# A change to a kernel

A Trainium2 kernel in raw Bass. Each change is traced through the code before it is run; then its result is given, and at the end why.

## The inputs

From the reference program:

~~~python
kernel_name = 'mk_dlrm_tower_d1_rec_r8_f6beb6'
~~~

The reference program's inputs, by name, type and shape:

~~~text
dense_ctx: float32 [2048, 16]
ids: int32 [2048, 40]
tbl_0: float32 [1250, 32]
tbl_1: float32 [1250, 32]
tbl_2: float32 [1000, 32]
tbl_3: float32 [1000, 32]
tbl_4: float32 [125000, 32]
tbl_5: float32 [125000, 32]
tbl_6: float32 [1250, 32]
tbl_7: float32 [12500, 32]
tbl_8: float32 [12500, 32]
tbl_9: float32 [125000, 32]
tbl_10: float32 [1000, 32]
tbl_11: float32 [1000, 32]
tbl_12: float32 [125000, 32]
tbl_13: float32 [1250, 32]
tbl_14: float32 [1000, 32]
tbl_15: float32 [1250, 32]
tbl_16: float32 [12500, 32]
tbl_17: float32 [1000, 32]
tbl_18: float32 [1250, 32]
tbl_19: float32 [1000, 32]
tbl_20: float32 [12500, 32]
tbl_21: float32 [1000, 32]
tbl_22: float32 [12500, 32]
tbl_23: float32 [1250, 32]
tbl_24: float32 [1000, 32]
tbl_25: float32 [12500, 32]
tbl_26: float32 [12500, 32]
tbl_27: float32 [1000, 32]
tbl_28: float32 [125000, 32]
tbl_29: float32 [12500, 32]
tbl_30: float32 [1000, 32]
tbl_31: float32 [1000, 32]
tbl_32: float32 [12500, 32]
tbl_33: float32 [12500, 32]
tbl_34: float32 [1000, 32]
tbl_35: float32 [1000, 32]
tbl_36: float32 [1250, 32]
tbl_37: float32 [125000, 32]
tbl_38: float32 [12500, 32]
tbl_39: float32 [12500, 32]
W_top1: float32 [32, 512]
b_top1: float32 [512]
W_top2: float32 [512, 256]
b_top2: float32 [256]
W_top3: float32 [256, 1]
L0_rec_W: float32 [780, 32, 32]
L0_rec_dense_w: float32 [780, 16]
L0_rec_dense_b: float32 [16]
L0_rec_gamma: float32 [16]
L0_rec_beta: float32 [16]
~~~

## The kernel

This version passes the check below. Lines that stand in the diff are not repeated here, as marked.

~~~python
import concourse.bass as bass
from concourse import mybir
from contextlib import ExitStack
F32 = mybir.dt.float32
F32R = mybir.dt.float32r
I32 = mybir.dt.int32
ALU = mybir.AluOpType
ACT = mybir.ActivationFunctionType
P = 128
# ... lines 10 to 86 stand in the diff
    H1, H2 = w2.shape
    M1, M2 = H1 // P, H2 // P
    C = w1.shape[0]
    assert BLOCKS >= 4 and BLOCKS % 2 == 0 and M1 == 4 and M2 == 2
    with ExitStack() as ctx:
        def sb(name, shape, dt=F32):
            return ctx.enter_context(nc.sbuf_tensor(name, shape, dt))
# ... lines 94 to 119 stand in the diff
        a2 = a1[:, 0:M2, :]
        y_sb = sb("y_sb", [1, BS])
# ... lines 122 to 133 stand in the diff
        dense_in = sem("dense_in")
        params_in = sem("params_in")
        ids_in = [sem(f"ids_in{s}") for s in range(2)]
        context_in = [sem(f"context_in{s}") for s in range(2)]
        gathered = [sem(f"gathered{g}") for g in range(GROUPS)]
        high_weights = sem("high_weights")
        low_weights = sem("low_weights")
        constants = sem("constants")
# ... lines 142 to 162 stand in the diff
                self.k, self.half, self.parity, self.first, self.last = k, half, parity, first, last
            def before(self):
                return Step(self.k - 1, self.half - (1 - self.parity), 1 - self.parity)
            def after(self):
                return Step(self.k + 1, self.half + self.parity, 1 - self.parity)
        def each_block(engine, emit):
            emit(Step(0, 0, 0, first=True))
            with engine.Fori(0, BLOCKS // 2 - 1) as i:
                emit(Step(2 * i + 1, i, 1))
                emit(Step(2 * i + 2, i + 1, 0))
            emit(Step(BLOCKS - 1, BLOCKS // 2 - 1, 1, last=True))
        ACT_STEPS = 9
        NORM_STEPS = 3
        @block.sync
        def _(sp):
            for piece in range(PIECES):
                s = piece % STAGES
                if piece >= STAGES:
                    sp.wait_ge(high_weights, piece - STAGES + 1)
                    sp.wait_ge(low_weights, piece - STAGES + 1)
                for copy in range(2):
                    sp.dma_start(staging[s][copy * E:(copy + 1) * E, :],
                                 w_units[:, piece * PIECE:(piece + 1) * PIECE]).then_inc(weights_in[s], 16)
        @block.gpsimd
        def _(pool):
            pool.memset(identity[:], 0.0).then_inc(constants, 1)
# ... lines 189 to 237 stand in the diff
                act.dma_start(ids_sb[:, b.parity, :, :],
                              ids[bass.ds(b.k * BS, BS), :].rearrange("(t p) f -> p t f", p=P)
                              ).then_inc(ids_in[b.parity], 16)
            def load_context(b):
                act.dma_start(z_cat[D:C, b.parity, :], ctx_t[:, bass.ds(b.k * BS, BS)]
# ... lines 243 to 255 stand in the diff
            act.dma_start(b1_sb[:, :], b1).then_inc(params_in, 16)
            act.dma_start(b2_sb[:, :], b2).then_inc(params_in, 16)
            def split_high(b, g):
                act.wait_ge(gathered[g], BT * GROUP * 16 * (b.k + 1))
                if not b.first or g >= XS_RING:
# ... lines 261 to 274 stand in the diff
                        last = act.activation(slot[half * 64:(half + 1) * 64, :, odd, :],
# ... lines 276 to 293 stand in the diff
                    act.activation(sq_sb[:, :], mlp_ps[0:D, 0, :], ACT.Square).then_inc(mlp_act, 1)
                    act.activation(hc_sb[:, :], mlp_ps[0:D, 0, :], ACT.Copy).then_inc(mlp_act, 1)
                elif stage == "variance":
                    act.activation(std_sb[:, :], mlp_ps[0:D, 0, :], ACT.Sqrt, bias=eps_sb[:, :]
                                   ).then_inc(mlp_act, 1)
                elif stage in ("up_low", "up_high"):
                    for m in range(2):
                        c = 2 * (stage == "up_high") + m
                        act.activation(a1[:, c, :], mlp_ps[:, m, :], ACT.Relu, bias=b1_sb[:, c:c + 1]
                                       ).then_inc(mlp_act, 1)
                elif stage == "middle_3":
                    for m in range(2):
                        last = act.activation(a2[:, m, :], mlp_ps[:, m, :], ACT.Relu,
                                              bias=b2_sb[:, m:m + 1])
                    last.then_inc(mlp_act, 1)
                elif stage == "out":
                    act.activation(y_sb[:, :], mlp_ps[0:1, 0, :], ACT.Copy).then_inc(mlp_act, 1)
                    act.wait_ge(mlp_act, done + ACT_STEPS)
                    act.dma_start(out[bass.ds(b.k * BS, BS), :].rearrange("b o -> o b"), y_sb[:, :]
# ... lines 313 to 360 stand in the diff
                dve.wait_ge(high_weights, piece + 1)
# ... lines 362 to 404 stand in the diff
                dve.wait_ge(normed, NORM_STEPS * b.k + 1)
                dve.tensor_tensor(rstd_sb[:, :], hc_sb[:, :], rstd_sb[:, :], ALU.mult).then_inc(normed, 1)
                dve.wait_ge(normed, NORM_STEPS * b.k + 2)
                dve.tensor_scalar(z_cat[0:D, b.parity, :], rstd_sb[:, :], gamma_sb[:, :], beta_sb[:, :],
# ... lines 409 to 428 stand in the diff
                if not b.first or g >= 1:
                    pe.wait_ge(movers_ready, seq)
                for pair in range(2):
                    for t in range(BT):
                        last = pe.matmul(
                            mover_ps[:, pair, t * P:(t + 1) * P],
                            x_split[:, g % XS_RING, t, 2 * pair:2 * pair + 2, :, :].rearrange("p f h e -> p (f h e)"),
                            identity_r[:, :], start=True, stop=True)
# ... lines 437 to 485 stand in the diff
                if stage == "center":
                    pe.wait_ge(h_copied, b.k + 1)
                elif stage == "variance":
                    pe.wait_ge(mlp_act, done + 2)
            def mlp(b, stage):
                done = ACT_STEPS * b.k
                if stage == "center":
                    last = pe.matmul(mlp_ps[0:D, 0, :], centering[:, :], h_sb[:, :], start=True, stop=True)
                elif stage == "variance":
                    last = pe.matmul(mlp_ps[0:D, 0, :], averaging[:, :], sq_sb[:, :], start=True, stop=True)
                elif stage in ("up_low", "up_high"):
                    if stage == "up_low":
                        pe.wait_ge(mlp_act, done + 3)
                        pe.wait_ge(normed, NORM_STEPS * (b.k + 1))
                        pe.wait_ge(context_in[b.parity], 16 * (b.half + 1))
                    else:
                        pe.wait_ge(mlp_act, done + 5)
                    for m in range(2):
                        c = 2 * (stage == "up_high") + m
                        last = pe.matmul(mlp_ps[:, m, :], w1_sb[:, c * P:(c + 1) * P], z_cat[:, b.parity, :],
                                         start=True, stop=True)
                elif stage != "out":
                    quarter = int(stage[-1])
                    if quarter == 0:
                        pe.wait_ge(mlp_act, done + 7)
                    m = quarter // 2
                    for c in range(quarter % 2 * 2, quarter % 2 * 2 + 2):
                        last = pe.matmul(mlp_ps[:, m, :], w2_sb[:, c, m * P:(m + 1) * P], a1[:, c, :],
                                         start=(c == 0), stop=(c == M1 - 1))
                else:
                    pe.wait_ge(mlp_act, done + 8)
                    for c in range(M2):
# ... lines 518 to 552 stand in the diff
    import numpy as np
    pair = {}
    for i in range(FIELDS):
# ... lines 556 to 577 stand in the diff
def kernel(**inputs):
# ... lines 579 to 590 stand in the diff
    arrays = {name: np.ascontiguousarray(a) for name, a in arrays.items()}
    nc = bacc.Bacc("TRN2", target_bir_lowering=False, num_devices=1)
    aps = {name: nc.dram_tensor(f"in_{name}", a.shape, mybir.dt.from_np(a.dtype), kind="ExternalInput").ap()
           for name, a in arrays.items()}
    out = nc.dram_tensor("out", (arrays["ids"].shape[0], 1), F32, kind="ExternalOutput").ap()
    tables = [aps.pop(f"tbl_{f}") for f in range(FIELDS)]
    interaction_tower(nc, tables=tables, out=out, **aps)
    result = run_bass_kernel_spmd(nc, [{f"in_{name}": a for name, a in arrays.items()}], core_ids=[0])
    return result.results[0]["out"]
~~~

## The check

Each version is built for the chip and then run in the instruction-level simulator with its race detector on. The run must end, and the outputs must be finite and agree with the reference within bounds. A version can fail by a data race, a semaphore race, a deadlock, NaN or inf, wrong values, a read of memory that it has not written, or a refusal by the build. The simulator fills memory that was never written with NaN and refuses most reads of bytes that still belong to an earlier tile.

## Change 1, to the kernel above

~~~diff
--- before.py
+++ after.py
@@ -10,77 +10,54 @@
 FIELDS = 40
 E = 32
 GROUP = 4
-OCTET = 8
 GROUPS = FIELDS // GROUP
-OCTETS = FIELDS // OCTET
 D = 16
+QUADS = 4
 LN_EPS = 1e-3
 BS = 256
 BT = BS // P
-def units_of(j):
-    octet, r = divmod(j, OCTET)
-    own = [] if r == 0 else [("S", octet)] if r <= GROUP else [("D", octet)]
-    return [("D", o) for o in range(octet)] + own
-SIZE = {"S": 1, "D": 2}
 def plan():
-    tiles, left = [], []
-    for j in range(FIELDS):
-        work = units_of(j)
-        while len(work) >= 2:
-            tiles.append([(j, *w) for w in work[:2]])
-            work = work[2:]
-        if work and left and left[0][1:] != (*work[0],):
-            tiles.append(left)
-            left = []
-        left += [(j, *w) for w in work]
-        full = 2 if j < GROUP + 1 or left and left[0][1] == "D" else 4
-        if left and (len(left) == full or j in (OCTET - 1, OCTET)):
-            tiles.append(left)
-            left = []
-    return tiles + [left] * bool(left)
+    tiles = []
+    for g in range(GROUPS):
+        left = []
+        for j in range(GROUP * g, GROUP * (g + 1)):
+            n = g + (j > GROUP * g)
+            tiles += [[(j, w, TILE_UNITS)] for w in range(0, n - n % TILE_UNITS, TILE_UNITS)]
+            if n % TILE_UNITS:
+                seg = (j, n - n % TILE_UNITS, n % TILE_UNITS)
+                if left and (left[-1][1:] != seg[1:] or (len(left) + 1) * seg[2] > TILE_UNITS):
+                    tiles.append(left)
+                    left = []
+                left = left + [seg]
+        tiles += [left] * bool(left)
+    return tiles
+TILE_UNITS = 4
 TILES = plan()
 NT = len(TILES)
-TILE_UNITS = 4
 RING = 3
-assert NT % 2 == 1 and NT % RING == 0
-STEP_OF = [max(seg[0] for seg in tile) for tile in TILES]
-assert STEP_OF == sorted(STEP_OF)
-TILES_BEFORE = [sum(t < j for t in STEP_OF) for j in range(FIELDS + 1)]
-GROUP_USED = [1 + max(i for i, tile in enumerate(TILES) if any(seg[0] // GROUP == g for seg in tile))
-              for g in range(GROUPS)]
-DIRECT_FROM, DIRECT_EVERY = 28, 8
-def doubles_in(i):
-    return sum(kind == "D" for _, kind, _ in TILES[i])
-def is_added(i):
-    return doubles_in(i) > 0 and not (i >= DIRECT_FROM and i % DIRECT_EVERY == 0)
-SUMS_BEFORE = [sum(is_added(i) for i in range(n)) for n in range(NT + 1)]
-NSUM = SUMS_BEFORE[NT]
-SEGMENTS = [seg for tile in TILES for seg in tile]
-UNIT_AT, SEGMENT_AT = {}, {}
-for seg in SEGMENTS:
-    UNIT_AT[seg] = sum(SIZE[other[1]] for other in SEGMENT_AT)
-    SEGMENT_AT[seg] = len(SEGMENT_AT)
-UNITS = sum(SIZE[seg[1]] for seg in SEGMENTS)
-SINGLE_AT = {seg: n for n, seg in enumerate(seg for seg in SEGMENTS if seg[1] == "S")}
-DOUBLE_AT = {seg: n for n, seg in enumerate(seg for seg in SEGMENTS if seg[1] == "D")}
-SINGLES, DOUBLES = len(SINGLE_AT), len(DOUBLE_AT)
-WINDOW_UNITS = 3 * OCTETS
-def window_at(kind, octet):
-    return 3 * octet + (kind == "D")
+assert NT % 2 == 0 and NT % RING == 0
+TILES_BEFORE = [sum(tile[0][0] < GROUP * g for tile in TILES) for g in range(GROUPS + 1)]
+GROUP_OF = [tile[0][0] // GROUP for tile in TILES]
+UNITS_IN = [sum(seg[2] for seg in tile) for tile in TILES]
+UNITS_BEFORE = [sum(UNITS_IN[:i]) for i in range(NT + 1)]
+UNITS = UNITS_BEFORE[NT]
 PIECES = 21
 PIECE = UNITS // PIECES * P
 assert UNITS % PIECES == 0
-FRONT_AT = [38, 0, 5] + [GROUP * g - 3 for g in range(3, GROUPS)]
-SPLIT_FIRST = {3: 8, 4: 12, 5: 16, 6: 20, 7: 24, 8: 28, 9: 31}
-SPLIT_FIRST_NEXT = {0: 35, 1: 37, 2: 38, 3: 39}
-SPLIT = {4: 3, 5: 10, 6: 16, 7: 21, 8: 25, 9: 29}
-SPLIT_NEXT = {0: 30, 1: 33, 2: 35, 3: 37}
-MLP_AT = {24: "center", 25: "variance", 27: "up_low", 28: "up_high", 29: "middle_0", 30: "middle_1",
-          31: "middle_2", 32: "middle_3", 34: "out"}
-MLP_NORM_AT = 26
-MLP_STAGES = len(MLP_AT)
+CONTRACT_LAG = 3
+def inside(g, share):
+    return TILES_BEFORE[g] + int(share * (TILES_BEFORE[g + 1] - TILES_BEFORE[g] - 1))
+SPLIT_AFTER = {inside(g, 0.3): (g + 1) % GROUPS for g in range(GROUPS)}
+FRONT_AFTER = {inside(g, 0.6): (g + 1) % GROUPS for g in range(GROUPS)}
+FIRST_SPLIT_PIECE = 6
+COPY_H_AFTER = CONTRACT_LAG - 1
+MLP_AFTER = {20: "center", 23: "variance", 28: "up_low", 30: "up_high", 33: "middle_0", 34: "middle_1",
+             36: "middle_2", 37: "middle_3", 41: "out"}
+MLP_NORM_AFTER = 25
+STORED_AFTER = 55
+MLP_STAGES = len(MLP_AFTER)
 XS_RING = 5
-def interaction_tower(nc, ids, tables, w_units, dw_doubles, dw_singles, dense_b, gamma, beta, ctx_t,
+def interaction_tower(nc, ids, tables, w_units, dw, dense_b, gamma, beta, ctx_t,
                       w1, b1, w2, b2, w3, out):
     B = ids.shape[0]
     BLOCKS = B // BS
@@ -94,26 +71,25 @@
         def sem(name):
             return ctx.enter_context(nc.semaphore(name))
         w_split = sb("w_split", [P, UNITS * P], F32R)
-        dwd = sb("dwd", [P, DOUBLES, D])
-        dws = sb("dws", [P, SINGLES, D])
-        windows = sb("windows", [P, 2, WINDOW_UNITS, BS])
+        dw_sb = sb("dw_sb", [P, UNITS, D])
+        windows = sb("windows", [P, 2, GROUPS, BS])
         movers = sb("movers", [P, 2, GROUP, BS], F32R)
-        x_nat = sb("x_nat", [P, OCTETS, BT, OCTET * E])
+        x_nat = sb("x_nat", [P, GROUPS, BT, GROUP * E])
         x_split = sb("x_split", [P, XS_RING, BT, GROUP, 2, E], F32R)
         products = sb("products", [P, RING, TILE_UNITS, BS])
-        sums = sb("sums", [P, RING, 2, BS])
         ids_sb = sb("ids_sb", [P, 2, BT, FIELDS], I32)
         identity = sb("identity", [P, P])
         identity_r = sb("identity_r", [P, P], F32R)
-        centering = sb("centering", [D, D])
+        centering = sb("centering", [P, D])
         averaging = sb("averaging", [D, D])
-        db_sb, gamma_sb, beta_sb = sb("db_sb", [D, 1]), sb("gamma_sb", [D, 1]), sb("beta_sb", [D, 1])
+        db_sb, gamma_sb, beta_sb = sb("db_sb", [P, 1]), sb("gamma_sb", [D, 1]), sb("beta_sb", [D, 1])
         w1_sb = sb("w1_sb", [C, H1])
         w2_sb = sb("w2_sb", [P, M1, H2])
         w3_sb = sb("w3_sb", [P, M2])
         b1_sb, b2_sb = sb("b1_sb", [P, M1]), sb("b2_sb", [P, M2])
-        h_sb, hc_sb, sq_sb = sb("h_sb", [D, BS]), sb("hc_sb", [D, BS]), sb("sq_sb", [D, BS])
-        std_sb, rstd_sb = h_sb, sq_sb
+        h_sb = sb("h_sb", [P, BS])
+        hc_sb, sq_sb, std_sb = sb("hc_sb", [D, BS]), sb("sq_sb", [D, BS]), sb("std_sb", [D, BS])
+        rstd_sb = sq_sb
         eps_sb = sb("eps_sb", [D, 1])
         z_cat = sb("z_cat", [C, 2, BS])
         a1 = sb("a1", [P, M1, BS])
@@ -122,12 +98,12 @@
         flats = [windows[0:64, 1, :, :].rearrange("p u b -> p (u b)"),
                  products[0:64, :, :, :].rearrange("p r u b -> p (r u b)")]
         staging = [flat[:, s * PIECE:(s + 1) * PIECE]
-                   for flat, size in zip(flats, (WINDOW_UNITS * BS, RING * TILE_UNITS * BS))
+                   for flat, size in zip(flats, (GROUPS * BS, RING * TILE_UNITS * BS))
                    for s in range(size // PIECE)]
         STAGES = len(staging)
         t_ps = ctx.enter_context(nc.psum_tensor("t_ps", [P, 2, TILE_UNITS, BS], F32))
         mover_ps = ctx.enter_context(nc.psum_tensor("mover_ps", [P, 2, BS], F32))
-        window_ps = ctx.enter_context(nc.psum_tensor("window_ps", [P, 2, BS], F32))
+        window_ps = ctx.enter_context(nc.psum_tensor("window_ps", [P, 2 * BS], F32))
         h_ps = ctx.enter_context(nc.psum_tensor("h_ps", [P, 2 * BS], F32))
         mlp_ps = ctx.enter_context(nc.psum_tensor("mlp_ps", [P, 2, BS], F32))
         weights_in = [sem(f"weights_in{s}") for s in range(len(staging))]
@@ -142,21 +118,19 @@
         identity_rounded = sem("identity_rounded")
         high_split = sem("high_split")
         low_split = sem("low_split")
+        h_cleared = sem("h_cleared")
         movers_transposed = sem("movers_transposed")
         windows_transposed = sem("windows_transposed")
         movers_ready = sem("movers_ready")
         windows_ready = sem("windows_ready")
         t_ready = sem("t_ready")
         multiplied = sem("multiplied")
-        added = sem("added")
         contracted = sem("contracted")
         h_copied = sem("h_copied")
         mlp_mm = sem("mlp_mm")
         mlp_act = sem("mlp_act")
         normed = sem("normed")
         out_done = sem("out_done")
-        def rows_of(g):
-            return x_nat[:, g // 2, :, g % 2 * GROUP * E:(g % 2 + 1) * GROUP * E]
         block = ctx.enter_context(nc.Block())
         class Step:
             def __init__(self, k, half, parity, first=False, last=False):
@@ -189,49 +163,39 @@
             pool.memset(centering[:], -1.0 / D).then_inc(constants, 1)
             pool.memset(averaging[:], 1.0 / D).then_inc(constants, 1)
             pool.memset(eps_sb[:], LN_EPS).then_inc(constants, 1)
-            pool.wait_ge(constants, 4)
-            pool.affine_select(out=identity[:], in_=identity[:], compare_op=ALU.not_equal, fill=1.0, base=0,
-                               pattern=[[-1, P]], channel_multiplier=1).then_inc(constants, 1)
-            pool.affine_select(out=centering[:], in_=centering[:], compare_op=ALU.not_equal,
-                               fill=1.0 - 1.0 / D, base=0, pattern=[[-1, D]], channel_multiplier=1
-                               ).then_inc(constants, 1)
-            def wait_for_slot(b, g):
+            to_be_read = [pool.alloc_register(f"to_be_read{s}") for s in range(2)]
+            pool.reg_mov(to_be_read[0], 1)
+            def finish_constants():
+                pool.wait_ge(constants, 4)
+                pool.affine_select(out=identity[:], in_=identity[:], compare_op=ALU.not_equal, fill=1.0,
+                                   base=0, pattern=[[-1, P]], channel_multiplier=1).then_inc(constants, 1)
+                for q in range(QUADS):
+                    pool.affine_select(out=centering[:], in_=centering[:], compare_op=ALU.not_equal,
+                                       fill=1.0 - 1.0 / D, base=-32 * q, pattern=[[-1, D]],
+                                       channel_multiplier=1).then_inc(constants, 1)
+                    pool.wait_ge(constants, 6 + q)
+            def gather(b, g):
                 if g == 0:
                     pool.wait_ge(ids_in[b.parity], 16 * (b.half + 1))
                 if not b.first:
-                    pool.wait_ge(high_split, GROUPS * (b.k - 1) + g + 1)
-                    pool.wait_ge(low_split, GROUPS * (b.k - 1) + g + 1)
-                    pool.wait_ge(windows_transposed, GROUPS * (b.k - 1) + (g | 1) + 1)
-            def gather(b, g):
+                    count = GROUPS * (b.k - 1) + g + 1 if b.last else to_be_read[g % 2]
+                    pool.wait_ge(low_split, count)
+                    pool.wait_ge(windows_transposed, count)
+                    if not b.last:
+                        pool.reg_add(to_be_read[(g + 1) % 2], to_be_read[g % 2], 1)
                 for t in range(BT):
                     for f in range(GROUP):
                         field = GROUP * g + f
                         pool.indirect_dma_start(
-                            rows_of(g)[:, t, f * E:(f + 1) * E], None, tables[field][:, :],
+                            x_nat[:, g, t, f * E:(f + 1) * E], None, tables[field][:, :],
                             bass.IndirectOffsetOnAxis(ap=ids_sb[:, b.parity, t, field:field + 1], axis=0)
                         ).then_inc(gathered[g], 16)
-            def split_low(b, g):
-                seq = GROUPS * b.k + g
-                pool.wait_ge(gathered[g], BT * GROUP * 16 * (b.k + 1))
-                pool.wait_ge(high_split, seq + 1)
-                xs = x_split[:, g % XS_RING, :, :, :, :]
-                pool.tensor_tensor(xs[:, :, :, 1, :],
-                                   rows_of(g).rearrange("p t (f e) -> p t f e", e=E),
-                                   xs[:, :, :, 0, :].bitcast(F32),
-                                   ALU.subtract).then_inc(low_split, 1)
-            LAG = 2
             def emit(b):
                 for g in range(GROUPS):
-                    wait_for_slot(b, g)
-                    if g >= LAG:
-                        split_low(b, g - LAG)
-                    elif not b.first:
-                        split_low(b.before(), g - LAG + GROUPS)
                     gather(b, g)
+                    if b.first and g == 0:
+                        finish_constants()
             each_block(pool, emit)
-            final = Step(BLOCKS - 1, BLOCKS // 2 - 1, 1)
-            for g in range(GROUPS - LAG, GROUPS):
-                split_low(final, g)
         @block.scalar
         def _(act):
             def load_ids(b):
@@ -243,13 +207,12 @@
                               ).then_inc(context_in[b.parity], 16)
             load_ids(Step(0, 0, 0))
             for dst, src in ((db_sb, dense_b), (gamma_sb, gamma), (beta_sb, beta)):
-                act.dma_start(dst[:, :], src.rearrange("(d o) -> d o", o=1)).then_inc(params_in, 16)
-            for s in range(OCTET):
-                act.dma_start(dwd[s * D:(s + 1) * D, :, :],
-                              dw_doubles[s:s + 1, :, :].broadcast_to([D, DOUBLES, D])).then_inc(dense_in, 16)
+                if dst is db_sb:
+                    act.wait_ge(h_cleared, 2)
+                act.dma_start(dst[0:D, :], src.rearrange("(d o) -> d o", o=1)).then_inc(params_in, 16)
             for s in range(GROUP):
-                act.dma_start(dws[s * E:(s + 1) * E, :, :],
-                              dw_singles[s:s + 1, :, :].broadcast_to([E, SINGLES, D])).then_inc(dense_in, 16)
+                act.dma_start(dw_sb[s * E:(s + 1) * E, :, :], dw[s:s + 1, :, :].broadcast_to([E, UNITS, D])
+                              ).then_inc(dense_in, 16)
             act.dma_start(w1_sb[:, :], w1).then_inc(params_in, 16)
             act.dma_start(w2_sb[:, :, :], w2.rearrange("(m p) n -> p m n", p=P)).then_inc(params_in, 16)
             act.dma_start(w3_sb[:, :], w3).then_inc(params_in, 16)
@@ -261,14 +224,14 @@
                     act.wait_ge(movers_transposed, GROUPS * b.k + g - XS_RING + 1)
                 xs = x_split[:, g % XS_RING, :, :, :, :]
                 act.activation(xs[:, :, :, 0, :],
-                               rows_of(g).rearrange("p t (f e) -> p t f e", e=E),
+                               x_nat[:, g, :, :].rearrange("p t (f e) -> p t f e", e=E),
                                ACT.Copy).then_inc(high_split, 1)
             def evacuate(b, g):
                 seq = GROUPS * b.k + g
                 act.wait_ge(movers_transposed, seq + 1)
                 if not b.first or g >= 2:
                     behind = b if g >= 2 else b.before()
-                    act.wait_ge(t_ready, NT * behind.k + GROUP_USED[(g - 2) % GROUPS])
+                    act.wait_ge(t_ready, NT * behind.k + TILES_BEFORE[(g - 2) % GROUPS + 1])
                 slot = movers[:, g % 2, :, :].rearrange("p (a c) b -> p a c b", c=2)
                 for odd in range(2):
                     for half in range(2):
@@ -276,18 +239,11 @@
                                               mover_ps[odd * 64:(odd + 1) * 64, :, :], ACT.Copy)
                 last.then_inc(movers_ready, 1)
                 act.wait_ge(windows_transposed, seq + 1)
-                octet = g // 2
                 if g == 0 and not b.first:
                     act.wait_ge(multiplied, NT * (b.k - 1) + 1)
-                if g % 2 == 0:
-                    act.activation(windows[:, b.parity, window_at("S", octet), :], window_ps[:, 0, :], ACT.Copy
-                                   ).then_inc(windows_ready, 1)
-                else:
-                    at = window_at("D", octet)
-                    act.activation(windows[:, b.parity, at:at + 2, :], window_ps[:, :, :],
-                                   ACT.Copy).then_inc(windows_ready, 1)
+                act.activation(windows[:, b.parity, g, :], window_ps[:, 0:BS], ACT.Copy).then_inc(windows_ready, 1)
             def mlp(b, stage):
-                stage_no = list(MLP_AT.values()).index(stage)
+                stage_no = list(MLP_AFTER.values()).index(stage)
                 act.wait_ge(mlp_mm, MLP_STAGES * b.k + stage_no + 1)
                 done = ACT_STEPS * b.k
                 if stage == "center":
@@ -313,48 +269,49 @@
                                   ).then_inc(out_done, 16)
             def copy_h(b):
                 act.wait_ge(contracted, NT * (b.k + 1))
-                act.activation(h_sb[:, :], h_ps[32 * b.parity:32 * b.parity + D, 0:BS], ACT.Identity,
+                act.activation(h_sb[:, :], h_ps[:, 0:BS], ACT.Identity,
                                bias=db_sb[:, :]).then_inc(h_copied, 1)
-            act.wait_ge(constants, 6)
+            act.wait_ge(constants, 9)
             act.activation(identity_r[:, :], identity[:, :], ACT.Copy).then_inc(identity_rounded, 1)
-            split_at_piece = {5: 0, 11: 1, 18: 2}
             for piece in range(PIECES):
                 s = piece % STAGES
                 act.wait_ge(weights_in[s], 32 * (piece // STAGES + 1))
                 act.activation(w_split[0:64, piece * PIECE:(piece + 1) * PIECE], staging[s][:, :], ACT.Copy
                                ).then_inc(high_weights, 1)
-                if piece in split_at_piece:
-                    split_high(Step(0, 0, 0, first=True), split_at_piece[piece])
+                if piece == FIRST_SPLIT_PIECE:
+                    split_high(Step(0, 0, 0, first=True), 0)
             evacuate(Step(0, 0, 0, first=True), 0)
             act.wait_ge(params_in, 8 * 16)
             def emit(b):
                 if not b.last:
                     load_ids(b.after())
                 load_context(b)
-                for j in range(FIELDS):
-                    if j == 6 and not b.first:
+                for i in range(NT):
+                    if i == COPY_H_AFTER and not b.first:
                         copy_h(b.before())
-                    if j == 39 and not b.first:
+                    if i in MLP_AFTER and not b.first:
+                        mlp(b.before(), MLP_AFTER[i])
+                    if i == STORED_AFTER and not b.first:
                         act.wait_ge(out_done, 16 * b.k)
-                    if j in MLP_AT and not b.first:
-                        mlp(b.before(), MLP_AT[j])
-                    for g in range(GROUPS):
-                        if (SPLIT_FIRST if b.first else SPLIT).get(g) == j:
-                            split_high(b, g)
-                        if (SPLIT_FIRST_NEXT if b.first else SPLIT_NEXT).get(g) == j and not b.last:
-                            split_high(b.after(), g)
-                        if FRONT_AT[g] == j and g > 0:
-                            evacuate(b, g)
-                    if j == FRONT_AT[0] and not b.last:
-                        evacuate(b.after(), 0)
+                    for events, do in ((SPLIT_AFTER, split_high), (FRONT_AFTER, evacuate)):
+                        if i in events and (events[i] > 0 or not b.last):
+                            do(b if events[i] > 0 else b.after(), events[i])
             each_block(act, emit)
             final = Step(BLOCKS - 1, BLOCKS // 2 - 1, 1)
             copy_h(final)
-            for stage in MLP_AT.values():
+            for stage in MLP_AFTER.values():
                 mlp(final, stage)
             act.wait_ge(out_done, 16 * BLOCKS)
         @block.vector
         def _(dve):
+            dve.memset(h_ps[:, :], 0.0).then_inc(h_cleared, 1)
+            dve.memset(db_sb[:, :], 0.0).then_inc(h_cleared, 1)
+            def split_low(b, g):
+                dve.wait_ge(high_split, GROUPS * b.k + g + 1)
+                dve.wait_ge(gathered[g], BT * GROUP * 16 * (b.k + 1))
+                xs = x_split[:, g % XS_RING, :, :, :, :]
+                dve.tensor_tensor(xs[:, :, :, 1, :], x_nat[:, g, :, :].rearrange("p t (f e) -> p t f e", e=E),
+                                  xs[:, :, :, 0, :].bitcast(F32), ALU.subtract).then_inc(low_split, 1)
             for piece in range(PIECES):
                 s = piece % STAGES
                 dve.wait_ge(weights_in[s], 32 * (piece // STAGES + 1))
@@ -362,43 +319,23 @@
                 at = slice(piece * PIECE, (piece + 1) * PIECE)
                 dve.tensor_tensor(w_split[64:P, at], staging[s][:, :], w_split[0:64, at].bitcast(F32),
                                   ALU.subtract).then_inc(low_weights, 1)
+                if piece == FIRST_SPLIT_PIECE:
+                    split_low(Step(0, 0, 0, first=True), 0)
             dve.wait_ge(params_in, 8 * 16)
-            def window_of(b, tile):
-                w = windows[:, b.parity, :, :]
-                (_, kind, octet), n = tile[0], len(tile)
-                at, size = window_at(kind, octet), SIZE[kind]
-                if n == 1:
-                    return size, w[:, at:at + size, :], None
-                if tile[1][1:] == tile[0][1:]:
-                    return size * n, w[:, at:at + size, :].rearrange("p u b -> p (u b)").unsqueeze(1
-                                     ).broadcast_to([P, n, size * BS]), n
-                if tile[1][1] == "S":
-                    return 3, w[:, at:at + 3, :], None
-                two = w[:, at - 1:at + 5, :].rearrange("p (d u) b -> p d (u b)", d=2)
-                return 4, two[:, :, BS:3 * BS], 2
             def multiply(b, i):
-                tile = TILES[i]
                 n = NT * b.k + i
                 dve.wait_ge(t_ready, n + 1)
-                if TILES_BEFORE[STEP_OF[i]] == i:
-                    dve.wait_ge(windows_ready, GROUPS * b.k + STEP_OF[i] // GROUP + 1)
+                if TILES_BEFORE[GROUP_OF[i]] == i:
+                    dve.wait_ge(windows_ready, GROUPS * b.k + GROUP_OF[i] + 1)
                 if not b.first or i >= RING:
                     dve.wait_ge(contracted, n + 1 - RING)
-                size, window, parts = window_of(b, tile)
-                dst = products[:, i % RING, 0:size, :]
-                t = t_ps[:, (i + b.parity) % 2, 0:size, :]
-                if parts:
-                    dst = dst.rearrange("p (n u) b -> p n (u b)", n=parts)
-                    t = t.rearrange("p (n u) b -> p n (u b)", n=parts)
+                segments = len(TILES[i])
+                _, w, count = TILES[i][0]
+                window = windows[:, b.parity, w:w + count, :].rearrange("p u b -> p (u b)")
+                dst = products[:, i % RING, 0:UNITS_IN[i], :].rearrange("p (s u) b -> p s (u b)", s=segments)
+                t = t_ps[:, i % 2, 0:UNITS_IN[i], :].rearrange("p (s u) b -> p s (u b)", s=segments)
+                window = window.unsqueeze(1).broadcast_to([P, segments, count * BS])
                 dve.tensor_tensor(dst, t, window, ALU.mult).then_inc(multiplied, 1)
-            def add(b, i):
-                if not is_added(i):
-                    return
-                dve.wait_ge(multiplied, NT * b.k + i + 1)
-                nd = doubles_in(i)
-                pair = products[:, i % RING, 0:2 * nd, :].rearrange("p (d h) b -> p d h b", h=2)
-                dve.tensor_tensor(sums[:, i % RING, 0:nd, :], pair[:, :, 0, :], pair[:, :, 1, :], ALU.add
-                                  ).then_inc(added, 1)
             def norm(b):
                 dve.wait_ge(mlp_act, ACT_STEPS * b.k + 3)
                 dve.reciprocal(rstd_sb[:, :], std_sb[:, :]).then_inc(normed, 1)
@@ -409,20 +346,15 @@
                                   ALU.mult, ALU.add).then_inc(normed, 1)
             def emit(b):
                 for i in range(NT):
-                    if i == TILES_BEFORE[MLP_NORM_AT] and not b.first:
+                    multiply(b, i)
+                    if i == MLP_NORM_AFTER and not b.first:
                         norm(b.before())
-                    multiply(b, i)
-                    if i >= 1:
-                        add(b, i - 1)
-                    elif not b.first:
-                        add(b.before(), NT - 1)
+                    if i in SPLIT_AFTER and (SPLIT_AFTER[i] > 0 or not b.last):
+                        split_low(b if SPLIT_AFTER[i] > 0 else b.after(), SPLIT_AFTER[i])
             each_block(dve, emit)
-            final = Step(BLOCKS - 1, BLOCKS // 2 - 1, 1)
-            add(final, NT - 1)
-            norm(final)
+            norm(Step(BLOCKS - 1, BLOCKS // 2 - 1, 1))
         @block.tensor
         def _(pe):
-            CONTRACT_LAG = 3
             def transpose_group(b, g):
                 seq = GROUPS * b.k + g
                 pe.wait_ge(low_split, seq + 1)
@@ -437,49 +369,33 @@
                 last.then_inc(movers_transposed, 1)
                 if not b.first or g >= 1:
                     pe.wait_ge(windows_ready, seq)
-                if g % 2 == 0:
-                    pe.wait_ge(gathered[g], BT * GROUP * 16 * (b.k + 1))
-                    for t in range(BT):
-                        last = pe.transpose(window_ps[:, 0, t * P:(t + 1) * P], rows_of(g)[:, t, :], identity[:, :])
-                else:
-                    pe.wait_ge(gathered[g], BT * GROUP * 16 * (b.k + 1))
-                    for half in range(2):
-                        for t in range(BT):
-                            last = pe.transpose(window_ps[:, half, t * P:(t + 1) * P],
-                                                x_nat[:, g // 2, t, half::2], identity[:, :])
+                pe.wait_ge(gathered[g], BT * GROUP * 16 * (b.k + 1))
+                for t in range(BT):
+                    last = pe.transpose(window_ps[:, t * P:(t + 1) * P], x_nat[:, g, t, :], identity[:, :])
                 last.then_inc(windows_transposed, 1)
             def interact(b, i):
                 n = NT * b.k + i
-                if TILES_BEFORE[STEP_OF[i]] == i:
-                    pe.wait_ge(movers_ready, GROUPS * b.k + STEP_OF[i] // GROUP + 1)
+                if TILES_BEFORE[GROUP_OF[i]] == i:
+                    pe.wait_ge(movers_ready, GROUPS * b.k + GROUP_OF[i] + 1)
                 if not isinstance(n, int) or n >= 2:
                     pe.wait_ge(multiplied, n - 1)
                 at = 0
-                for seg in TILES[i]:
-                    j = seg[0]
-                    for u in range(UNIT_AT[seg], UNIT_AT[seg] + SIZE[seg[1]]):
-                        last = pe.matmul(t_ps[:, (i + b.parity) % 2, at, :], w_split[:, u * P:(u + 1) * P],
+                for j, _, count in TILES[i]:
+                    for _ in range(count):
+                        u = UNITS_BEFORE[i] + at
+                        last = pe.matmul(t_ps[:, i % 2, at, :], w_split[:, u * P:(u + 1) * P],
                                          movers[:, j // GROUP % 2, j % GROUP, :], start=True, stop=True)
                         at += 1
                 last.then_inc(t_ready, 1)
             def contract(b, i):
-                if is_added(i):
-                    pe.wait_ge(added, NSUM * b.k + SUMS_BEFORE[i + 1])
-                else:
-                    pe.wait_ge(multiplied, NT * b.k + i + 1)
-                acc = h_ps[32 * b.parity:32 * b.parity + D, 0:BS]
-                parts, at = [], 0
-                for q, seg in enumerate(TILES[i]):
-                    if seg[1] == "S":
-                        parts.append((dws[:, SINGLE_AT[seg], :], products[:, i % RING, at, :]))
-                    elif is_added(i):
-                        parts.append((dwd[:, DOUBLE_AT[seg], :], sums[:, i % RING, q, :]))
-                    else:
-                        parts += [(dwd[:, DOUBLE_AT[seg], :], products[:, i % RING, at + h, :]) for h in range(2)]
-                    at += SIZE[seg[1]]
-                for q, (dw, moving) in enumerate(parts):
-                    last = pe.matmul(acc, dw, moving, start=(i == 0 and q == 0),
-                                     stop=(i == NT - 1 and q == len(parts) - 1))
+                pe.wait_ge(multiplied, NT * b.k + i + 1)
+                if i == 0 and not b.first:
+                    pe.wait_ge(h_copied, b.k)
+                for at in range(UNITS_IN[i]):
+                    u = UNITS_BEFORE[i] + at
+                    q = u % QUADS
+                    last = pe.matmul(h_ps[32 * q:32 * q + D, 0:BS], dw_sb[:, u, :], products[:, i % RING, at, :],
+                                     start=(u < QUADS), stop=(u >= UNITS - QUADS))
                 last.then_inc(contracted, 1)
             def mlp_waits(b, stage):
                 done = ACT_STEPS * b.k
@@ -518,35 +434,33 @@
                         last = pe.matmul(mlp_ps[0:1, 0, :], w3_sb[:, c:c + 1], a2[:, c, :],
                                          start=(c == 0), stop=(c == M2 - 1))
                 last.then_inc(mlp_mm, 1)
-            pe.wait_ge(constants, 6)
+            pe.wait_ge(constants, 9)
             pe.wait_ge(identity_rounded, 1)
             transpose_group(Step(0, 0, 0, first=True), 0)
             pe.wait_ge(low_weights, PIECES)
             pe.wait_ge(high_weights, PIECES)
-            pe.wait_ge(dense_in, 16 * (OCTET + GROUP))
+            pe.wait_ge(dense_in, 16 * GROUP)
+            pe.wait_ge(h_cleared, 1)
             pe.wait_ge(params_in, 8 * 16)
             def emit(b):
-                for j in range(FIELDS):
-                    if j in MLP_AT and not b.first:
-                        mlp_waits(b.before(), MLP_AT[j])
-                    for g in range(1, GROUPS):
-                        if FRONT_AT[g] == j:
-                            transpose_group(b, g)
-                    if j == FRONT_AT[0] and not b.last:
-                        transpose_group(b.after(), 0)
-                    for i in range(TILES_BEFORE[j], TILES_BEFORE[j + 1]):
-                        interact(b, i)
-                        if i == TILES_BEFORE[j] and j in MLP_AT and not b.first:
-                            mlp(b.before(), MLP_AT[j])
-                        if i >= CONTRACT_LAG:
-                            contract(b, i - CONTRACT_LAG)
-                        elif not b.first:
-                            contract(b.before(), NT + i - CONTRACT_LAG)
+                for i in range(NT):
+                    stage = None if b.first else MLP_AFTER.get(i)
+                    if stage:
+                        mlp_waits(b.before(), stage)
+                    interact(b, i)
+                    if stage:
+                        mlp(b.before(), stage)
+                    if i >= CONTRACT_LAG:
+                        contract(b, i - CONTRACT_LAG)
+                    elif not b.first:
+                        contract(b.before(), NT + i - CONTRACT_LAG)
+                    if i in FRONT_AFTER and (FRONT_AFTER[i] > 0 or not b.last):
+                        transpose_group(b if FRONT_AFTER[i] > 0 else b.after(), FRONT_AFTER[i])
             each_block(pe, emit)
             final = Step(BLOCKS - 1, BLOCKS // 2 - 1, 1)
             for i in range(NT - CONTRACT_LAG, NT):
                 contract(final, i)
-            for stage in MLP_AT.values():
+            for stage in MLP_AFTER.values():
                 mlp_waits(final, stage)
                 mlp(final, stage)
 def layouts(w, dense_w):
@@ -556,22 +470,15 @@
         for j in range(i + 1, FIELDS):
             pair[i, j] = len(pair)
     w_units = np.zeros((E, UNITS, P), w.dtype)
-    dw_doubles = np.zeros((OCTET, DOUBLES, D), dense_w.dtype)
-    dw_singles = np.zeros((GROUP, SINGLES, D), dense_w.dtype)
-    for seg in SEGMENTS:
-        j, kind, octet = seg
-        rows = E // SIZE[kind]
-        for s in range(P // rows):
-            i = OCTET * octet + s
-            if i >= j:
-                continue
-            for h in range(SIZE[kind]):
-                w_units[:, UNIT_AT[seg] + h, s * rows:(s + 1) * rows] = w[pair[i, j]][h::SIZE[kind], :].T
-            if kind == "D":
-                dw_doubles[s, DOUBLE_AT[seg]] = dense_w[pair[i, j]]
-            else:
-                dw_singles[s, SINGLE_AT[seg]] = dense_w[pair[i, j]]
-    return w_units.reshape(E, UNITS * P), dw_doubles, dw_singles
+    dw = np.zeros((GROUP, UNITS, D), dense_w.dtype)
+    order = [(j, first + n) for tile in TILES for j, first, count in tile for n in range(count)]
+    for u, (j, window) in enumerate(order):
+        for s in range(GROUP):
+            i = GROUP * window + s
+            if i < j:
+                w_units[:, u, s * E:(s + 1) * E] = w[pair[i, j]].T
+                dw[s, u] = dense_w[pair[i, j]]
+    return w_units.reshape(E, UNITS * P), dw
 def by_partition(v):
     import numpy as np
     return np.asarray(v).reshape(-1, P).T
@@ -579,12 +486,12 @@
     import numpy as np
     import concourse.bacc as bacc
     from concourse.bass_utils import run_bass_kernel_spmd
-    w_units, dw_doubles, dw_singles = layouts(np.asarray(inputs["L0_rec_W"]), np.asarray(inputs["L0_rec_dense_w"]))
+    w_units, dw = layouts(np.asarray(inputs["L0_rec_W"]), np.asarray(inputs["L0_rec_dense_w"]))
     arrays = {"ids": inputs["ids"]}
     for f in range(FIELDS):
         arrays[f"tbl_{f}"] = inputs[f"tbl_{f}"]
     arrays.update(
-        w_units=w_units, dw_doubles=dw_doubles, dw_singles=dw_singles,
+        w_units=w_units, dw=dw,
         dense_b=inputs["L0_rec_dense_b"], gamma=inputs["L0_rec_gamma"], beta=inputs["L0_rec_beta"],
         ctx_t=np.asarray(inputs["dense_ctx"]).T, w1=inputs["W_top1"], b1=by_partition(inputs["b_top1"]),
         w2=inputs["W_top2"], b2=by_partition(inputs["b_top2"]), w3=by_partition(inputs["W_top3"]))
~~~

### Trace

1. Diff in order.
   - Constants: `plan()` now packs up to four units per tile; `SPLIT_AFTER`, `FRONT_AFTER` and `MLP_AFTER` are indexed by tile.
   - Buffers: `dw_sb`, `windows` [P,2,10,BS], `x_nat` [P,10,2,128], `centering`, `db_sb` and `h_sb` on 128 partitions, `std_sb` its own buffer, `sums` gone.
   - Semaphores: `h_cleared` new, `added` gone.
   - Pool: constants finished after gather 0 (total 9), register waits, `split_low` removed.
   - ACT: parameter DMAs, `evacuate`, `copy_h` over all partitions, new schedule.
   - DVE: two memsets, `split_low` added, `multiply` simplified, `add` removed.
   - PE: one transpose form, `contract` into four quadrants of `h_ps`, `h_copied` wait.
   - Host: `layouts` emits `w_units` and `dw`.

2. Plan by hand. Group 0 gives one tile [1,2,3]; group 1 gives [4],[5,6],[7]; group 2 four; group 3 gives 13, 14, 15, then [12]. The groups give 1,3,4,4,5,7,8,8,9,11 tiles, so NT=60, even and divisible by 3. `TILES_BEFORE` = 0,1,4,8,12,17,24,32,40,49,60. Units are the sum of 4g+3, which is 210; 210/21 gives PIECE=1280. Both asserts hold. `layouts` walks the same tile order as `UNITS_BEFORE`. Fields j=4g have windows 0..g-1, others 0..g, and `i < j` masks the rest, so every pair appears once.

3. Space per partition: `w_split` 107520, `dw_sb` 13440, `windows` 20480, `movers` 8192, `x_nat` 10240, `x_split` 10240, `products` 12288, the rest about 19250; near 201650 bytes. The Trainium skill on SBUF gives about 208 KiB usable, so more than 10 KiB stays free. PSUM: 4+1+1+1+1 = 8 banks.

4. Staging: `GROUPS * BS`=2560 gives two stages and 3072 gives two, so STAGES=4. Piece 4 waits for high and low counts 1, and each consumer waits 32, then 64. `products` is first overwritten by DVE after its `t_ready` wait, and PE raises `t_ready` only after it has waited `low_weights` and `high_weights` for all PIECES, so both readers are done. `windows[:,1]` is first written by evacuation of block 1, after `multiplied` reaches 1. No overlap is unordered.

5. Constants. Four memsets, wait 4; identity makes 5; the first centering select makes 6, then wait 6, 7, 8, 9 between selects. Do in-place selects overlap? Each is waited before the next. The select at base -32q puts 1-1/D at p=32q+d and leaves -1/D elsewhere. PE and ACT wait 9.

6. Pool registers. `to_be_read[0]`=1. Block 1, g=0 waits 1 and sets register 1 to 2; g=1 waits 2 and sets register 0 to 3; g=9 waits 10 and leaves 11 in register 0. Block 2, g=0 needs 10*(2-1)+1=11, which matches. The last block uses the integer formula. The dropped `high_split` wait could matter, since ACT also reads `x_nat`; but `dve.wait_ge(high_split, GROUPS * b.k + g + 1)` precedes each `low_split`, so the order is transitive. `windows_transposed` covers PE.

7. Uninitialised rows. `copy_h` reads all 128 rows of `h_ps`, while matmuls write rows 32q..32q+15. Are rows 32q+16..31 written? `dve.memset(h_ps[:, :], 0.0)` writes them, and PE waits `h_cleared` 1 before contracting. `db_sb` is zeroed second, and ACT waits 2 before its DMA to 0:D. Unused rows therefore give 0 + 0 in `h_sb`, and -1/D times 0 is 0. The bias enters in quadrant 0 only, once.

8. Accumulation flags. Units 0,1,2 (tile 0) and 3 (tile 1) start quadrants 0,1,2,3; units 206..209 stop each once. Does a start in quadrant 1 wipe quadrant 0's partial sum in the same bank? The Trainium skill on PSUM says the zero region is bank by written quadrants, and groups in different quadrants are independent. A 16-column output stays in its quadrant and only bits are cleared, so the zero rows persist. All four quadrants accumulate correctly.

9. Reuse of the single `h_ps`. Contract of block k tile 0 is issued at i=3 and waits `h_copied` k. ACT issues `copy_h` at i=2, needing `contracted` 60k, which PE reaches at its i=2 through tile 59. No cycle follows, and no PE write meets ACT's read of that bank.

10. Schedule. `SPLIT_AFTER` = {0:1,1:2,4:3,8:4,13:5,18:6,26:7,34:8,42:9,52:0}; `FRONT_AFTER` = {0:1,2:2,5:3,9:4,14:5,20:6,28:7,36:8,44:9,55:0}. The tightest is i=0. PE: interact 0, contract 57 of the previous block, then transpose group 1, waiting `low_split` 10k+2. DVE multiply 0 waits `contracted` 60k-2, which that contract supplies, then `split_low` waits on ACT's `split_high`, issued first. ACT then evacuates group 1, and PE interact 1 gets its movers. At i=2 PE contracts 59 before transposing 2, so ACT's `copy_h` then evacuate runs through. At i=55 evacuate 0 of the next block waits `t_ready` 60k+49, already passed.

11. Rings. `split_high` of the next block's group 0 waits `movers_transposed` 10k+6, the former owner of slot 0, reached at i=14. `t_ps` slot i%2 is safe through `multiplied` n-1 because NT is even; `products` through `contracted` n-2. Movers wait for group g-2's tiles. Windows of the other parity wait `multiplied` 60k+1 for block k+1, which ends block k-1's reads.

12. Multiply shapes: [21,22] in group 5 has window 4, count 2, two segments, so 4 units and both sides are [P,2,512]. One input is PSUM, one SBUF. Legal on DVE.

13. MLP. ACT and PE meet each stage in the same order. At i=25 DVE norm waits for ACT's variance of i=23; PE up_low at 28 waits `normed`. PE interact 28 needs multiply 26, after norm, which needs nothing later than PE's i=25. `std_sb`, `hc_sb` and the `sq_sb` alias are rewritten by ACT only after the `normed` to `mlp_mm` chain. `h_sb` is rewritten after ACT has waited for the center matmul. The `out_done` wait at i=55 follows the store of i=41.

14. Ids. `load_ids` of block k+1 overwrites the parity of k-1. ACT has waited `gathered` for all ten groups of k-1 by then.

15. Weighing. The riskiest new access is the four interleaved groups in one `h_ps` bank with a 128-row read; `start=(u < QUADS)` per quadrant, the memset and the `h_copied` wait close it. Register waits carry the residual doubt about the builder. No fault was found, so the forecast is a pass.

Verdict before the run: it passes the check (chance of passing: 86 in 100).

### Result

The version passed the check.

## Why change 1 passed

A near version deadlocked:

~~~text
DeadlockException: Deadlock detected!
simulate(): machine quiescent with 12 timeline(s) still parked — deadlock:
  Core 0: ACT waits for PE, PE waits for DVE, DVE waits for ACT.
  The program has branches, so an instruction said to be still to come may never run.
  Core 0: ACT is stuck at I-1345 (Activation, kernel.py:236): movers_transposed (Sem127) is 1 and must be >= 2. PE I-3409 (Matmult, kernel.py:363) would add 1, but comes 4 instructions after I-3405, where PE is stuck; 38 more instructions would add to it.
[cut]
~~~

From that version to this one:

~~~diff
--- before.py
+++ after.py
@@ -164,6 +164,6 @@
             pool.memset(averaging[:], 1.0 / D).then_inc(constants, 1)
             pool.memset(eps_sb[:], LN_EPS).then_inc(constants, 1)
-            waits_carrier = pool.alloc_register("waits_carrier")
-            pool.reg_mov(waits_carrier, 0)
+            to_be_read = [pool.alloc_register(f"to_be_read{s}") for s in range(2)]
+            pool.reg_mov(to_be_read[0], 1)
             def finish_constants():
                 pool.wait_ge(constants, 4)
@@ -179,7 +179,9 @@
                     pool.wait_ge(ids_in[b.parity], 16 * (b.half + 1))
                 if not b.first:
-                    pool.wait_ge(low_split, GROUPS * (b.k - 1) + g + 1)
-                    pool.wait_ge(windows_transposed, GROUPS * (b.k - 1) + g + 1)
-                    pool.reg_add(waits_carrier, waits_carrier, 1)
+                    count = GROUPS * (b.k - 1) + g + 1 if b.last else to_be_read[g % 2]
+                    pool.wait_ge(low_split, count)
+                    pool.wait_ge(windows_transposed, count)
+                    if not b.last:
+                        pool.reg_add(to_be_read[(g + 1) % 2], to_be_read[g % 2], 1)
                 for t in range(BT):
                     for f in range(GROUP):
@@ -292,5 +294,5 @@
                     if i == STORED_AFTER and not b.first:
                         act.wait_ge(out_done, 16 * b.k)
-                    for events, do in ((FRONT_AFTER, evacuate), (SPLIT_AFTER, split_high)):
+                    for events, do in ((SPLIT_AFTER, split_high), (FRONT_AFTER, evacuate)):
                         if i in events and (events[i] > 0 or not b.last):
                             do(b if events[i] > 0 else b.after(), events[i])
~~~

Tile 0 is the only key that `SPLIT_AFTER` and `FRONT_AFTER` share, and both map it to group 1. At that position ACT must issue `split_high` for group 1 before it blocks in `evacuate`, which waits `act.wait_ge(movers_transposed, seq + 1)`. PE supplies that count only in `transpose_group`, after `pe.wait_ge(low_split, seq + 1)`. DVE supplies `low_split` only after `dve.wait_ge(high_split, GROUPS * b.k + g + 1)`, which ACT supplies. The line `for events, do in ((SPLIT_AFTER, split_high), (FRONT_AFTER, evacuate)):` puts the supplier first.

The near version had the two pairs the other way round. In block 0, ACT reached `evacuate` of group 1 with `seq` = 1 and waited for `movers_transposed` 2. The message reports exactly that: value 1, needed 2, and "ACT waits for PE, PE waits for DVE, DVE waits for ACT". ACT's `split_high` stood behind its own blocked wait. The Pool register edits in the same diff carry no part of this cycle: the message names only ACT, PE and DVE.

The deciding rule comes from the code's waits, each engine's instructions being taken in program order, and the message confirms it. At every other group the split has a smaller tile index than the front, so the order within one index does not matter.

The trace in hindsight. Step 10 decided it: it listed `0:1` in both maps, called i=0 the tightest place, and followed `split_low` to ACT's `split_high`, "issued first". Recounting the tile plan, both maps, the space total and the semaphore targets gives the trace's values. The doubt in step 15 over register-valued waits is settled as far as build and simulator go: both `wait_ge` calls with `to_be_read` were accepted. Their behaviour on the chip is not run.

To carry over. When two schedule maps drive several engines, find the indices they share and check that each engine issues the step that supplies the others before the step that waits on them.
